# A change to a kernel

A Trainium2 kernel in raw Bass. Each change is traced through the code before it is run; then its result is given, and at the end why.

## The inputs

The reference program's inputs, by name, type and shape:

~~~text
x: float32 [16, 512, 256]
adj: float32 [16, 512, 512]
L0_gnn_Wv: float32 [256, 256]
L0_gnn_bv: float32 [256]
L0_gnn_aw: float32 [512, 1]
L0_gnn_ab: float32 [1]
L0_gnn_Wk: float32 [3, 256, 256]
L0_gnn_bk: float32 [3, 256]
L1_gnn_Wq_w: float32 [256, 256]
L1_gnn_Wq_b: float32 [256]
L1_gnn_Wk_w: float32 [256, 256]
L1_gnn_Wk_b: float32 [256]
L1_gnn_Wv_w: float32 [256, 256]
L1_gnn_Wv_b: float32 [256]
~~~

## The kernel

This version passes the check below. Parts that the changes do not touch are left out, as marked.

~~~python
# ... lines 1 to 8 stand in the diff
    ACT = mybir.ActivationFunctionType
    P = 128
    B, N, D = x.shape
    T = N // P
    C = D // P
    E = D + 2
    NEG_SLOPE = 0.2
# ... lines 16 to 19 left out
    ctx = ExitStack()
    with ctx:
        def sb(name, shape, dt=f32):
            return ctx.enter_context(nc.sbuf_tensor(name, shape, dt))
        def sem(name, n=None):
# ... lines 25 to 30 stand in the diff
        w_hi = sb("w_hi", [P, C, 2 * D + E], f32r)
        w_lo = sb("w_lo", [P, C, 2 * D + E], f32r)
        m_hi = sb("m_hi", [P, C, D], f32r)
        m_lo = sb("m_lo", [P, C, D], f32r)
        wv_hi = sb("wv_hi", [P, C, E], f32r)
        wv_lo = sb("wv_lo", [P, C, E], f32r)
        u0_bias = sb("u0_bias", [P, E])
        bv1_row = sb("bv1_row", [P, D])
        g_bias = sb("g_bias", [P, C])
# ... lines 40 to 42 left out
        xt = sb("xt", [P, 2, C, N])
        xt_hi = sb("xt_hi", [P, C, N], f32r)
        xt_lo = sb("xt_lo", [P, C, N], f32r)
        u0 = sb("u0", [P, 2, T, E])
        xw1 = sb("xw1", [P, T, D])
        y2_hi = sb("y2_hi", [P, T, E], f32r)
        y2_lo = sb("y2_lo", [P, T, D], f32r)
        sj_slope = sb("sj_slope", [P, T])
        alpha = sb("alpha", [P, T, N])
        e2 = sb("e2", [P, 2, N])
        alpha_hi = sb("alpha_hi", [P, 2, T, N], f32r)
        alpha_lo = sb("alpha_lo", [P, 2, T, N], f32r)
        y1 = sb("y1", [P, 2, D])
        y1_hi = sb("y1_hi", [P, T, D], f32r)
        y1_lo = sb("y1_lo", [P, T, D], f32r)
        sum0 = sb("sum0", [P, T])
        inv0 = sb("inv0", [P, T])
        h = sb("h", [P, 2, D])
        x1 = sb("x1", [P, T, D])
        x1_bv = sb("x1_bv", [P, T, D])
        x1t_hi = sb("x1t_hi", [P, C, N], f32r)
        x1t_lo = sb("x1t_lo", [P, C, N], f32r)
        g_hi = sb("g_hi", [P, C, N], f32r)
        g_lo = sb("g_lo", [P, C, N], f32r)
        v_hi = sb("v_hi", [P, T, E], f32r)
        v_lo = sb("v_lo", [P, T, D], f32r)
        gamma = sb("gamma", [P, T])
        p_hi = sb("p_hi", [P, T, N], f32r)
        p_lo = sb("p_lo", [P, T, N], f32r)
# ... lines 72 to 84 left out
        out_sb = shared[:, 2048:3072].rearrange("p (t d) -> p t d", t=T)
        p_full = shared[:, 3072:5120].rearrange("p (t n) -> p t n", t=T)
        w_raw = shared[:, 0:2 * (2 * D + E)].rearrange("p (c n) -> p c n", c=C)
        at = 2 * (2 * D + E)
        def stage(n):
            nonlocal at
# ... lines 91 to 97 stand in the diff
        bv0_row = stage(D)
        bq_b = stage(D)
# ... lines 100 to 110 stand in the diff
        XW12 = [ps[6], ps[1], ps[3], ps[4]]
        XW0S = [ps[0], ps[2], ps[7], ps[5]]
        SI = ps[7]
        TY1 = [ps[6], ps[0], ps[1], ps[2]]
        PV = [ps[3], ps[6], ps[4], ps[5]]
# ... lines 116 to 128 stand in the diff
        scores_done, x1t_done = sem("scores_done"), sem("x1t_done")
        g_done, v_done = sem("g_done"), sem("v_done")
        xw1_ready, y2_hi_ready, y1_hi_ready = sem("xw1_ready"), sem("y2_hi_ready"), sem("y1_hi_ready")
        exps_ready, x1_ready, out_ready = sem("exps_ready"), sem("x1_ready"), sem("out_ready")
        p_exp_ready, p_hi_ready = sem("p_exp_ready"), sem("p_hi_ready")
        x1t_hi_ready, g_hi_ready, v_hi_ready = sem("x1t_hi_ready"), sem("g_hi_ready"), sem("v_hi_ready")
        u0_ready, y2_lo_ready, sj_slope_ready = sem("u0_ready"), sem("y2_lo_ready"), sem("sj_slope_ready")
        sum0_ready, inv0_ready = sem("sum0_ready"), sem("inv0_ready")
        y1_ready, y1_lo_ready = sem("y1_ready"), sem("y1_lo_ready")
        max_ready, alpha_ready = sem("max_ready"), sem("alpha_ready")
        p_ready, p_lo_ready = sem("p_ready"), sem("p_lo_ready")
# ... lines 140 to 143 left out
        xt_hi_ready, xt_lo_ready = sem("xt_hi_ready"), sem("xt_lo_ready")
        alpha_hi_ready, alpha_lo_ready = sem("alpha_hi_ready"), sem("alpha_lo_ready")
# ... lines 146 to 148 left out
        passed = sem("passed")
        block = ctx.enter_context(nc.Block())
        class Step:
# ... lines 152 to 157 left out
            def tile(self, k, t):
                n = T * (self.it + k) + t + 1
                if self.pair is None:
                    return n
                return self.value(n, lambda: self.pair * (2 * T) + n)
            def chunk(self, k, c):
                return self.tile(k, (c + 1) * (T // 2) - 1)
            def done(self, k):
                return self.tile(k, T - 1)
            def loads(self, k):
                n = 16 * ((self.it + k) // 2 + 1)
                if self.pair is None:
                    return n
                return self.value(("loads", n), lambda: self.pair * 16 + n)
            def stores(self, k):
                n = 16 * (self.it + k + 1)
                if self.pair is None:
                    return n
# ... lines 176 to 181 stand in the diff
                return self.it + k if self.pair is None else self.pair * 2 + (self.it + k)
        def steps(eng, step, first):
            for it in range(first, FIRST_LOOPED):
                step(Step(eng, None, it, {}))
            with eng.Fori(1, PAIRS + 1) as pair:
                values = {}
                step(Step(eng, pair, 0, values))
                step(Step(eng, pair, 1, values))
            for it in range(LAST_LOOPED + 1, B + 1):
                step(Step(eng, None, it, {}))
# ... lines 192 to 199 stand in the diff
                sp.dma_start(dst, src).then_inc(semaphore, 16)
            def load_xt(slot, graph):
                load(xt[:, slot, :, :], x_t[graph].rearrange("(p c) n -> p c n", c=C), xt_loaded[slot])
            def load_x(slot, graph):
                load(x_sb[:, slot, :, :], x[graph].rearrange("(p t) d -> p t d", t=T), x_loaded[slot])
# ... lines 205 to 208 left out
            load(w_raw[:, :, D:2 * D], w0_all[2].rearrange("(p c) n -> p c n", c=C), w12_loaded)
            load(wv0_raw, wv0.rearrange("(p c) n -> p c n", c=C), wa_loaded)
            load(aw_row, aw.to_broadcast([P, 2 * D]), wa_loaded)
            load(bv0_row, bv0.to_broadcast([P, D]), wa_loaded)
            load(ab_col, ab.to_broadcast([P, 1]), wa_loaded)
# ... lines 214 to 222 stand in the diff
            load(bq_b, bq_row.to_broadcast([P, D]), w1_loaded)
            load(bk_b, bk_row.to_broadcast([P, D]), w1_loaded)
            load(bv1_row[:, :], bv1.to_broadcast([P, D]), w1_loaded)
            load_x(0, 0)
            load_adj(1, 1)
            load_x(1, 1)
            def step(at):
                if at.live(0) and at.live(2):
                    wait(sp, xt_lo_ready, at.done(0))
# ... lines 232 to 238 stand in the diff
                if at.live(0) and at.live(2):
# ... lines 240 to 246 stand in the diff
                for n, (stationary, moving) in enumerate(terms):
                    width = moving.shape[-1]
                    last = pe.matmul(dst[:, 0:width], stationary, moving,
                                     start=(n == 0), stop=(n == len(terms) - 1))
                return last
            def nodes(t):
                return slice(t * P, (t + 1) * P)
            def scores(at):
                wait(pe, g_lo_ready, at.done(0))
                for t in range(T):
                    if t == T - 1:
                        wait(pe, v_lo_ready, at.done(0))
                    product(SCORES[t], [
# ... lines 260 to 292 stand in the diff
                        last0s.then_inc(w0s_done, 1)
            def si_rows(at):
                wait(pe, u0_ready, at.done(2))
                for t in range(T):
                    column = u0[:, at.slot(2), t, D + 1:D + 2]
# ... lines 298 to 322 stand in the diff
                    for t in range(T):
# ... lines 324 to 329 stand in the diff
                        if cc == 0 and c == 1 and at.live(0):
                            wait(pe, r2_ready, at.tile(0, 0))
                        terms = ((m_hi, x1t_hi), (m_hi, x1t_lo), (m_lo, x1t_hi))
                        for n, (s, m) in enumerate(terms):
                            last = pe.matmul(G[c][:, :], s[:, cc, nodes(c)], m[:, cc, :],
                                             start=(cc == 0 and n == 0), stop=(cc == C - 1 and n == 2))
                        if cc == C - 1:
                            last.then_inc(g_done, T // C)
            def v_product(at):
                for t in range(T):
# ... lines 340 to 347 stand in the diff
                        (s[:, c, nodes(t)], m[:, c, :])
# ... lines 349 to 401 stand in the diff
            def step(at):
                s0, s1, s2 = at.slot(0), at.slot(1), at.slot(2)
                def exp_p(t):
                    wait(act, scores_done, at.tile(0, t))
                    wait(act, gamma_ready, at.tile(0, t))
                    wait(act, p_lo_ready, at.tile(-1, t))
                    act.activation(p_full[:, t, :], SCORES[t][:, :], ACT.Exp,
                                   bias=gamma[:, t:t + 1]).then_inc(p_exp_ready, 1)
# ... lines 410 to 423 left out
                if at.live(1):
                    for t in range(T):
                        wait(act, y1_ready, at.tile(1, t))
                        if t == 0:
                            wait(act, ty1_done, at.done(0))
                        act.activation(y1_hi[:, t, :], y1[:, t % 2, :], ACT.Copy).then_inc(y1_hi_ready, 1)
                def xw_tile(t):
# ... lines 431 to 442 stand in the diff
                            wait(act, out_stored, at.stores(-2))
                        if t % 2 == 0:
# ... lines 445 to 452 stand in the diff
                        if t == 0:
                            wait(act, si_done, at.done(2))
                            wait(act, sj_slope_ready, at.done(2))
                        wait(act, alpha_lo_ready, at.tile(1, t))
# ... lines 457 to 461 left out
                        act.activation(e2[:, t % 2, :], SI[:, :], ACT.Exp, scale=NEG_SLOPE,
                                       bias=sj_slope[:, t:t + 1]).then_inc(exps_ready, 1)
                if at.live(0):
                    exps(0)
                if at.live(1):
                    for c in range(C):
                        wait(act, x1t_done, at.chunk(1, c))
                        if c == 0:
                            wait(act, scores_done, at.done(0))
# ... lines 471 to 480 stand in the diff
                                       bias=g_bias[:, c:c + 1]).then_inc(g_hi_ready, T // C)
                    for t in range(T):
                        wait(act, v_done, at.tile(1, t))
                        if t == 0:
                            wait(act, pv_done, at.done(0))
                        act.activation(v_hi[:, t, 0:D], V[t][:, 0:D], ACT.Copy).then_inc(v_hi_ready, 1)
# ... lines 487 to 489 left out
        def _(dve):
            def split_lo(dst, src, hi):
                return dve.tensor_tensor(dst, src, plain(hi), ALU.subtract)
# ... lines 493 to 497 left out
            w12, w0s = slice(0, 2 * D), slice(2 * D, 2 * D + E)
# ... lines 499 to 511 left out
            dve.wait_ge(w0s_split, 1)
            split_lo(w_lo[:, :, w0s], w_raw[:, :, w0s], w_hi[:, :, w0s]).then_inc(w0s_split, 1)
            dve.memset(u0_bias[:, D:E], 0.0).then_inc(setup_step, 1)
            dve.tensor_tensor(zc[:, 2:3], zc[:, 0:1], zc[:, 1:2], ALU.add).then_inc(setup_step, 1)
            dve.wait_ge(setup_step, len(wanted) + 3)
            dve.tensor_tensor(u0_bias[:, D:D + 1], zc[:, 2:3], ab_col, ALU.add).then_inc(setup_step, 1)
            dve.tensor_tensor(u0_bias[:, 0:D], u0_bias[:, 0:D], bk0_rows[:, 2 * D:3 * D], ALU.add).then_inc(setup_step, 1)
            layer0_steps = len(wanted) + 5
            dve.wait_ge(setup_step, layer0_steps)
# ... lines 521 to 537 stand in the diff
                    if at.live(0):
                        wait(dve, p_exp_ready, at.tile(0, t))
                        dve.tensor_tensor(p_full[:, t, :], p_full[:, t, :], adj[:, s0, t, :],
                                          ALU.mult).then_inc(p_ready, 1)
                def p_split(t):
                    if at.live(0):
                        wait(dve, p_hi_ready, at.tile(0, t))
                        split_lo(p_lo[:, t, :], p_full[:, t, :], p_hi[:, t, :]).then_inc(p_lo_ready, 1)
# ... lines 546 to 561 left out
                def y1_tile(t):
                    if at.live(1):
                        y1_sum(t)
                        y1_inv(t)
                        y1_full(t)
# ... lines 567 to 578 left out
                y1_tile(2)
                if at.live(1):
                    y1_split(1)
                y1_tile(3)
# ... lines 583 to 590 stand in the diff
                        dve.tensor_tensor(alpha[:, t, :], alpha[:, t, :], e2[:, t % 2, :], ALU.max).then_inc(max_ready, 1)
                def a_mul(t):
                    if at.live(2):
                        wait(dve, max_ready, at.tile(2, t))
                        if t == 0:
                            wait(dve, adj_loaded[s2], at.loads(2))
                        dve.tensor_tensor(alpha[:, t, :], alpha[:, t, :], adj[:, s2, t, :],
                                          ALU.mult).then_inc(alpha_ready, 1)
                def h_sum(t):
                    if at.live(1):
# ... lines 601 to 607 stand in the diff
                        wait(dve, h_ready, at.tile(1, t))
                        if t == 0:
                            wait(dve, x_loaded[s1], at.loads(1))
                        wait(dve, x1_ready, at.tile(0, t))
                        dve.scalar_tensor_tensor(r[:, t, :], h[:, t % 2, :], 0.0, x_sb[:, s1, t, :],
                                                 ALU.max, ALU.add).then_inc(r_ready, 1)
# ... lines 614 to 661 left out
                residual0(2)
                mean_var0(1)
                h_sum(3)
                stat0(2)
# ... lines 666 to 675 stand in the diff
                inverse1(0)
                residual1(0)
                stat1(0)
                if at.live(0):
# ... lines 680 to 682 left out
                mean_var1(0)
                if at.live(1):
                    for c in range(C):
                        wait(dve, x1t_hi_ready, at.chunk(1, c))
# ... lines 687 to 692 stand in the diff
                a_mul(0)
                mean_var1(1)
                stat1(2)
                a_max(1)
# ... lines 697 to 704 left out
                if at.live(1):
                    for c in range(C):
                        wait(dve, g_hi_ready, at.chunk(1, c))
                        dve.scalar_tensor_tensor(g_lo[:, c, :], G[c][:, :], g_bias[:, c:c + 1], plain(g_hi[:, c, :]),
                                                 ALU.add, ALU.subtract).then_inc(g_lo_ready, T // C)
                a_max(3)
                if at.live(1):
                    for t in range(T):
                        wait(dve, v_hi_ready, at.tile(1, t))
                        dve.tensor_tensor(gamma[:, t:t + 1], V[t][:, D:D + 1], gamma_bias[:, :], ALU.add).then_inc(gamma_ready, 1)
                        split_lo(v_lo[:, t, :], V[t][:, 0:D], v_hi[:, t, 0:D]).then_inc(v_lo_ready, 1)
                        if t == 0:
# ... lines 717 to 739 stand in the diff
            def hi(dst, src):
# ... lines 741 to 746 stand in the diff
            pool.affine_select(out=ident[:, :], in_=ident[:, :], compare_op=ALU.not_equal, fill=1.0, base=0,
                               pattern=[[-1, P]], channel_multiplier=1).then_inc(consts_made, 1)
            def inverse_deviation(at, k, pair, mv, mv_ready, var, var_ready, rstd, rstd_ready, read, tile):
                a, b = 2 * pair, 2 * pair + 2
                wait(pool, mv_ready, at.tile(k, b - 1))
                wait(pool, read, at.tile(k - 1, tile))
                pool.sem_inc(passed, 1)
                pool.tensor_scalar(var[:, a:b], mv[:, a:b, 1:2].rearrange("p t o -> p (t o)"), EPS, None,
                                   ALU.add).then_inc(var_ready, T // 2)
# ... lines 756 to 759 left out
            def layer1_scale(at, pair):
                inverse_deviation(at, -1, pair, mv1, mv1_ready, var1, var1_ready, rstd1, rstd1_ready, out_ready, T - 1)
                wait(pool, rstd1_ready, at.chunk(-1, pair))
                pool.sem_inc(passed, 1)
                for t in range(2 * pair, 2 * pair + 2):
# ... lines 765 to 782 stand in the diff
                pool.sem_inc(passed, 1)
                hi(alpha_hi[:, at.slot(1), t, :], alpha[:, t, :]).then_inc(alpha_hi_ready, 1)
                wait(pool, alpha_hi_ready, at.tile(1, t))
                pool.tensor_tensor(alpha_lo[:, at.slot(1), t, :], alpha[:, t, :], plain(alpha_hi[:, at.slot(1), t, :]),
# ... lines 787 to 803 stand in the diff
                        pool.tensor_tensor(x1_bv[:, t, :], x1[:, t, :], bv1_row[:, :], ALU.add).then_inc(x1_bv_ready, 1)
                if at.live(1):
                    layer0_scale(at, 0)
                    layer0_scale(at, 1)
            steps(pool, step, -2)
def kernel(**inputs):
# ... lines 810 to 815 left out
    B, N, D = x.shape
    x_t = x.reshape(B, 128, N // 128, D).transpose(0, 3, 2, 1).reshape(B, D, N)
    adj_t = adj.reshape(B, 128, N // 128, N).transpose(0, 3, 2, 1).reshape(B, N, N)
    arrays = {
        "x": x, "x_t": x_t, "adj_t": adj_t,
# ... lines 821 to 829 stand in the diff
    nc = _bacc.Bacc("TRN2", target_bir_lowering=False, num_devices=1)
    args = [nc.dram_tensor(k, v.shape, _mybir.dt.from_np(v.dtype), kind="ExternalInput").ap() for k, v in arrays.items()]
    args.append(nc.dram_tensor("out_dram", (B, N, D), _mybir.dt.float32, kind="ExternalOutput").ap())
    gnn_two_layer_kernel(nc, *args)
    r = _run(nc, [arrays], core_ids=[0])
    return r.results[0]["out_dram"]
~~~

## The check

Each version is built for the chip and then run in the instruction-level simulator with its race detector on. The run must end, and the outputs must be finite and agree with the reference within bounds. A version can fail by a data race, a semaphore race, a deadlock, NaN or inf, wrong values, a read of memory that it has not written, or a refusal by the build. The simulator fills memory that was never written with NaN and refuses most reads of bytes that still belong to an earlier tile.

## Change 1, to the kernel above

~~~diff
--- before.py
+++ after.py
@@ -1,8 +1,8 @@
 import concourse.bass as bass
 from concourse import mybir
 from contextlib import ExitStack
-def gnn_two_layer_kernel(nc, x, x_t, adj_t, w0_all, wv0, bv0, aw, ab, bk0, wq, wk, wv_t,
-                         bq_row, bk_row, bq_col, bk_col, bv1, out):
+def gnn_two_layer_kernel(nc, x, x_t, adj_t, w0_all, wv0, bv0, aw, ab, bk0, wq_bq, wk, wv_t,
+                         bq_row, bk_row, bk_col, bv1, out):
     f32 = mybir.dt.float32
     f32r = mybir.dt.float32r
     ALU = mybir.AluOpType
@@ -25,6 +25,8 @@
             if n is None:
                 return ctx.enter_context(nc.semaphore(name))
             return [ctx.enter_context(nc.semaphore(f"{name}_{t}")) for t in range(n)]
+        def plain(ap):
+            return ap.bitcast(f32)
         ident = sb("ident", [P, P])
         minus_half = sb("minus_half", [P, T])
         one_zero = sb("one_zero", [P, T, 2])
@@ -91,7 +93,7 @@
             at += n
             return shared[:, at - n:at]
         wv0_raw = stage(C * D).rearrange("p (c n) -> p c n", c=C)
-        wq_raw = stage(C * D).rearrange("p (c n) -> p c n", c=C)
+        wq_raw = stage(C * (D + 1)).rearrange("p (c n) -> p c n", c=C)
         wk_raw = stage(C * D).rearrange("p (c n) -> p c n", c=C)
         wvt_raw = stage(C * E).rearrange("p (c n) -> p c n", c=C)
         aw_row = stage(2 * D)
@@ -100,11 +102,11 @@
         bk_b = stage(D)
         ab_col = stage(1)
         zc = stage(4)
-        bq_c = stage(C)
         bk_c = stage(C)
         assert at <= 5 * T * D
         bk0_rows = x1_bv[:, :, :].rearrange("p t d -> p (t d)")[:, 0:3 * D]
         dots = p_hi[:, :, :].rearrange("p t n -> p (t n)").rearrange("p (s d) -> p s d", d=D)
+        m_raw = x1_bv[:, :, :].rearrange("p t d -> p (t d)")[:, 0:C * (D + 1)].rearrange("p (c n) -> p c n", c=C)
         ps = [ctx.enter_context(nc.psum_tensor(f"bank{i}", [P, N], f32)) for i in range(8)]
         SCORES = [ps[0], ps[1], ps[2], ps[7]]
         TY2 = [ps[3], ps[4], ps[5], ps[7]]
@@ -116,13 +118,20 @@
         X1T = [ps[0], ps[1]]
         G = [ps[2], ps[3]]
         V = [ps[6], ps[4], ps[5], ps[7]]
+        M = [ps[4], ps[5]]
+        def ty1_bank(at, t):
+            return TY2[t] if at.is_step(-1) else TY1[t]
+        def xw_banks(at, t):
+            n = t % 2 if at.is_step(-1) else t
+            return XW12[n], XW0S[n]
         w12_loaded, w0_loaded, wa_loaded = sem("w12_loaded"), sem("w0_loaded"), sem("wa_loaded")
         wqk_loaded, w1_loaded = sem("wqk_loaded"), sem("w1_loaded")
         adj_loaded, x_loaded, xt_loaded = sem("adj_loaded", 2), sem("x_loaded", 2), sem("xt_loaded", 2)
         out_stored = sem("out_stored")
         consts_made = sem("consts_made")
         w12_split, w0s_split = sem("w12_split"), sem("w0s_split")
-        m_done, m_split, setup_step = sem("m_done"), sem("m_split"), sem("setup_step")
+        m_done, m_copied, wk_bq_placed = sem("m_done"), sem("m_copied"), sem("wk_bq_placed")
+        w1_hi_made, w1_split, setup_step = sem("w1_hi_made"), sem("w1_split"), sem("setup_step")
         ones_made = sem("ones_made")
         w12_done, w0s_done, si_done = sem("w12_done"), sem("w0s_done"), sem("si_done")
         ty2_done, ty1_done, pv_done = sem("ty2_done"), sem("ty1_done"), sem("pv_done")
@@ -176,6 +185,8 @@
                 return self.value(("stores", n), lambda: self.pair * 32 + n)
             def live(self, k):
                 return self.pair is not None or 0 <= self.it + k < B
+            def is_step(self, it):
+                return self.pair is None and self.it == it
             def slot(self, k):
                 return (self.it + k) % 2
             def graph(self, k):
@@ -192,8 +203,6 @@
         def wait(eng, semaphore, count):
             if not isinstance(count, int) or count > 0:
                 eng.wait_ge(semaphore, count)
-        def plain(ap):
-            return ap.bitcast(f32)
         @block.sync
         def _(sp):
             def load(dst, src, semaphore):
@@ -214,9 +223,8 @@
             load(w_raw[:, :, 2 * D:3 * D], w0_all[0].rearrange("(p c) n -> p c n", c=C), w0_loaded)
             load(bk0_rows, bk0.to_broadcast([P, 3 * D]), w0_loaded)
             load_xt(1, 1)
-            load(wq_raw, wq.rearrange("(c p) n -> p c n", p=P), wqk_loaded)
+            load(wq_raw, wq_bq.rearrange("(c p) n -> p c n", p=P), wqk_loaded)
             load(wk_raw, wk.rearrange("(c p) n -> p c n", p=P), wqk_loaded)
-            load(bq_c, bq_col, wqk_loaded)
             load(bk_c, bk_col, wqk_loaded)
             load_adj(0, 0)
             load(wvt_raw[:, :, 0:D], wv_t.rearrange("(c p) n -> p c n", p=P), w1_loaded)
@@ -232,7 +240,13 @@
                     load_xt(at.slot(2), at.graph(2))
                     wait(sp, r_ready, at.tile(0, T - 1))
                     load_x(at.slot(2), at.graph(2))
-                if at.live(-1):
+                if at.is_step(B):
+                    rows = out[B - 1].rearrange("(p t) d -> p t d", t=T)
+                    for half in range(2):
+                        some = slice(half * T // 2, (half + 1) * T // 2)
+                        wait(sp, out_ready, at.chunk(-1, half))
+                        sp.dma_start(rows[:, some, :], out_sb[:, some, :]).then_inc(out_stored, 16)
+                elif at.live(-1):
                     wait(sp, out_ready, at.done(-1))
                     sp.dma_start(out[at.graph(-1)].rearrange("(p t) d -> p t d", t=T),
                                  out_sb).then_inc(out_stored, 16)
@@ -240,7 +254,7 @@
                     wait(sp, p_ready, at.tile(0, T - 1))
                     load_adj(at.slot(2), at.graph(2))
             steps(sp, step, 0)
-            sp.wait_ge(out_stored, 16 * B)
+            sp.wait_ge(out_stored, 16 * (B + 1))
         @block.tensor
         def _(pe):
             def product(dst, terms):
@@ -260,33 +274,51 @@
                         (s[:, c, nodes(t)], m[:, c, :])
                         for c in range(C) for s, m in ((g_hi, x1t_hi), (g_hi, x1t_lo), (g_lo, x1t_hi))
                     ]).then_inc(scores_done, 1)
-            def transition(at, dst, hi, lo, done, k):
-                a_hi, a_lo = alpha_hi[:, at.slot(k), :, :], alpha_lo[:, at.slot(k), :, :]
-                return product(dst, [
-                    term for j in range(T) for term in (
-                        (a_hi[:, j, done], hi[:, j, :]), (a_lo[:, j, done], hi[:, j, :]), (a_hi[:, j, done], lo[:, j, :]))
-                ])
+            def aggregate(dst, a_hi, a_lo, y_hi, y_lo, t, sources=range(T), arrive=None):
+                for j in sources:
+                    if arrive is not None:
+                        arrive(j)
+                    terms = ((a_hi, y_hi), (a_lo, y_hi), (a_hi, y_lo))
+                    for n, (a, y) in enumerate(terms):
+                        last = pe.matmul(dst[:, 0:y.shape[-1]], a[:, j, nodes(t)], y[:, j, :],
+                                         start=(j == 0 and n == 0), stop=(j == T - 1 and n == 2))
+                return last
             def ty2(at):
-                wait(pe, alpha_lo_ready, at.done(1))
+                def alpha_tile(j):
+                    wait(pe, alpha_lo_ready, at.tile(1, j))
                 wait(pe, y2_lo_ready, at.done(1))
+                a_hi, a_lo = alpha_hi[:, at.slot(1), :, :], alpha_lo[:, at.slot(1), :, :]
                 for t in range(T):
                     if t == T - 1:
-                        wait(pe, p_exp_ready, at.done(0))
-                    transition(at, TY2[t], y2_hi, y2_lo, nodes(t), 1).then_inc(ty2_done, 1)
+                        if at.live(0):
+                            wait(pe, p_exp_ready, at.done(0))
+                        else:
+                            wait(pe, exps_ready, at.done(1))
+                    elif at.is_step(-1) and t == 1:
+                        pe.wait_ge(m_copied, 3)
+                    aggregate(TY2[t], a_hi, a_lo, y2_hi, y2_lo, t,
+                              arrive=alpha_tile if t == 0 else None).then_inc(ty2_done, 1)
             def xw(at, tiles, parts=("w12", "w0s")):
+                x_hi, x_lo = (x1t_hi, x1t_lo) if at.is_step(-1) else (xt_hi, xt_lo)
                 if 0 in tiles:
                     wait(pe, xt_lo_ready, at.done(2))
                 for t in tiles:
-                    if t == 2:
+                    if at.is_step(-1):
+                        if t == 0:
+                            wait(pe, y2_lo_ready, at.tile(1, 1))
+                        elif t > 1:
+                            wait(pe, y2_lo_ready, at.tile(2, t - 2))
+                    elif t == 2:
                         wait(pe, y1_ready, at.done(1))
+                    to12, to0s = xw_banks(at, t)
                     passes = [(s[:, c, nodes(t)], w, c) for c in range(C)
-                              for s, w in ((xt_hi, w_hi), (xt_hi, w_lo), (xt_lo, w_hi))]
+                              for s, w in ((x_hi, w_hi), (x_hi, w_lo), (x_lo, w_hi))]
                     for n, (x_part, w_part, c) in enumerate(passes):
                         start, stop = n == 0, n == len(passes) - 1
                         if "w12" in parts:
-                            last12 = pe.matmul(XW12[t][:, :], x_part, w_part[:, c, 0:2 * D], start=start, stop=stop)
+                            last12 = pe.matmul(to12[:, :], x_part, w_part[:, c, 0:2 * D], start=start, stop=stop)
                         if "w0s" in parts:
-                            last0s = pe.matmul(XW0S[t][:, 0:E], x_part, w_part[:, c, 2 * D:2 * D + E], start=start, stop=stop)
+                            last0s = pe.matmul(to0s[:, 0:E], x_part, w_part[:, c, 2 * D:2 * D + E], start=start, stop=stop)
                     if "w12" in parts:
                         last12.then_inc(w12_done, 1)
                     if "w0s" in parts:
@@ -298,25 +330,27 @@
                     last = pe.transpose(SI[:, nodes(t)], column.to_broadcast([P, P]), ident[:, :])
                 last.then_inc(si_done, T)
             def ty1(at, t):
+                def y1_tile(j):
+                    wait(pe, y1_lo_ready, at.tile(1, j))
+                if t in (0, 2) and at.live(2) and not at.is_step(-1):
+                    wait(pe, y2_lo_ready, at.tile(2, t // 2))
+                aggregate(ty1_bank(at, t), alpha_hi[:, at.slot(1), :, :], alpha_lo[:, at.slot(1), :, :], y1_hi, y1_lo, t,
+                          arrive=y1_tile if t == 0 else None).then_inc(ty1_done, 1)
+            def pv(at, t, sources=range(T)):
+                def p_tile(j):
+                    wait(pe, p_lo_ready, at.tile(0, j))
                 if t == 0:
-                    wait(pe, y1_lo_ready, at.done(1))
-                if t in (0, 2) and at.live(2):
-                    wait(pe, y2_lo_ready, at.tile(2, t // 2))
-                transition(at, TY1[t], y1_hi, y1_lo, nodes(t), 1).then_inc(ty1_done, 1)
-            def pv(at, t):
-                if t == 0:
-                    wait(pe, p_lo_ready, at.done(0))
                     if at.live(2):
                         wait(pe, y2_lo_ready, at.tile(2, 2))
+                    elif at.live(1):
+                        wait(pe, y1_ready, at.tile(1, 0))
                 elif t == 1 and at.live(1):
                     wait(pe, h_ready, at.tile(1, 0))
                 elif t == 2 and at.live(2):
                     wait(pe, y2_lo_ready, at.done(2))
-                product(PV[t], [
-                    term for j in range(T) for term in (
-                        (p_hi[:, j, nodes(t)], v_hi[:, j, :]), (p_lo[:, j, nodes(t)], v_hi[:, j, :]),
-                        (p_hi[:, j, nodes(t)], v_lo[:, j, :]))
-                ]).then_inc(pv_done, 1)
+                last = aggregate(PV[t], p_hi, p_lo, v_hi, v_lo, t, sources, p_tile if t == 0 else None)
+                if T - 1 in sources:
+                    last.then_inc(pv_done, 1)
             def x1_transposes(at):
                 wait(pe, x1_ready, at.done(1))
                 for c in range(C):
@@ -324,6 +358,8 @@
                         last = pe.transpose(X1T[c][:, nodes(t)], x1[:, t, nodes(c)], ident[:, :])
                     last.then_inc(x1t_done, T // C)
             def g_product(at):
+                if at.is_step(-1):
+                    pe.wait_ge(w1_split, 1)
                 for cc in range(C):
                     wait(pe, x1t_lo_ready, at.chunk(1, cc))
                     for c in range(C):
@@ -340,8 +376,6 @@
                     if t < T - 1:
                         if at.live(0):
                             wait(pe, r2_ready, at.tile(0, t + 1))
-                        elif t == 1:
-                            wait(pe, y2_lo_ready, at.done(2))
                     elif at.live(2):
                         wait(pe, exps_ready, at.tile(2, T - 1))
                     product(V[t], [
@@ -349,53 +383,77 @@
                         for c in range(C) for s, m in ((x1t_hi, wv_hi), (x1t_hi, wv_lo), (x1t_lo, wv_hi))
                     ]).then_inc(v_done, 1)
             def step(at):
-                if at.it == -2 and at.pair is None:
+                if at.is_step(-2):
                     first_step(at)
                     return
-                ahead = at.it == -1 and at.pair is None
+                if at.is_step(-1):
+                    ahead_step(at)
+                    return
+                if not at.live(2):
+                    closing_step(at)
+                    return
+                scores(at)
+                ty2(at)
+                xw(at, (0, 1, 2))
+                for t in range(T):
+                    ty1(at, t)
+                xw(at, (3,))
+                pv(at, 0)
+                si_rows(at)
+                pv(at, 1)
+                x1_transposes(at)
+                pv(at, 2)
+                pv(at, 3)
+                g_product(at)
+                v_product(at)
+            def first_step(at):
+                pe.wait_ge(w12_split, 2)
+                xw(at, (0, 1), ("w12",))
+                pe.wait_ge(w0s_split, 2)
+                xw(at, range(T), ("w0s",))
+                xw(at, (2,), ("w12",))
+                pe.wait_ge(consts_made, 4)
+                si_rows(at)
+                xw(at, (3,), ("w12",))
+            def layer1_weights(at):
+                pe.wait_ge(wqk_loaded, 16 * 3)
+                pe.wait_ge(y2_lo_ready, T)
+                for c in range(C):
+                    product(M[c], [(wk_raw[:, o, nodes(c)], wq_raw[:, o, :]) for o in range(C)])
+                for c in range(C):
+                    last = product(M[0][:, E + c:E + c + 1], [(wq_raw[:, o, nodes(c)], bk_c[:, o:o + 1]) for o in range(C)])
+                last.then_inc(m_done, 1)
+            def ahead_step(at):
+                xw(at, (0,))
+                layer1_weights(at)
+                xw(at, (1,))
+                ty2(at)
+                for t in range(T):
+                    ty1(at, t)
+                xw(at, (2, 3))
+                x1_transposes(at)
+                si_rows(at)
+                g_product(at)
+                v_product(at)
+            def closing_step(at):
                 if at.live(0):
                     scores(at)
-                if ahead:
-                    pe.wait_ge(m_split, 1)
-                    xw(at, (0, 1))
                 if at.live(1):
                     ty2(at)
-                if at.live(2):
-                    xw(at, (2,) if ahead else (0, 1, 2))
-                if at.live(1):
+                    pv(at, 0)
                     for t in range(T):
                         ty1(at, t)
-                if at.live(2):
-                    xw(at, (3,))
-                if at.live(0):
-                    pv(at, 0)
-                if at.live(2):
-                    si_rows(at)
-                if at.live(0):
                     pv(at, 1)
-                if at.live(1):
+                    pv(at, 2)
                     x1_transposes(at)
-                if at.live(0):
-                    pv(at, 2)
                     pv(at, 3)
-                if at.live(1):
                     g_product(at)
                     v_product(at)
-            def first_step(at):
-                pe.wait_ge(w12_split, 2)
-                xw(at, range(T), ("w12",))
-                pe.wait_ge(w0s_split, 2)
-                xw(at, range(T), ("w0s",))
-                pe.wait_ge(consts_made, 4)
-                si_rows(at)
-                pe.wait_ge(wqk_loaded, 16 * 4)
-                pe.wait_ge(y2_lo_ready, T)
-                for c in range(C):
-                    product(ps[c], [(wk_raw[:, o, nodes(c)], wq_raw[:, o, :]) for o in range(C)])
-                    product(ps[2][:, c:c + 1], [(wq_raw[:, o, nodes(c)], bk_c[:, o:o + 1]) for o in range(C)])
-                    last = product(ps[2][:, C + c:C + c + 1],
-                                   [(wk_raw[:, o, nodes(c)], bq_c[:, o:o + 1]) for o in range(C)])
-                last.then_inc(m_done, 1)
+                elif at.live(0):
+                    for sources in (range(T - 1), range(T - 1, T)):
+                        for t in range(T - 1):
+                            pv(at, t, sources)
+                    pv(at, T - 1)
             steps(pe, step, -2)
         @block.scalar
         def _(act):
@@ -431,12 +489,14 @@
                     wait(act, w12_done, at.tile(2, t))
                     if t == 0:
                         wait(act, y1_ready, at.done(1))
-                    act.activation(xw1[:, t, :], XW12[t][:, 0:D], ACT.Copy).then_inc(xw1_ready, 1)
-                    act.activation(y2_hi[:, t, 0:D], XW12[t][:, D:2 * D], ACT.Copy).then_inc(y2_hi_ready, 1)
+                    act.activation(xw1[:, t, :], xw_banks(at, t)[0][:, 0:D], ACT.Copy).then_inc(xw1_ready, 1)
+                    act.activation(y2_hi[:, t, 0:D], xw_banks(at, t)[0][:, D:2 * D], ACT.Copy).then_inc(y2_hi_ready, 1)
                 if at.live(2):
                     xw_tile(0)
                     xw_tile(1)
                     xw_tile(2)
+                    if at.is_step(-1):
+                        xw_tile(3)
                 if at.live(-1):
                     for t in range(T):
                         if t == 0:
@@ -445,8 +505,9 @@
                             wait(act, shift1_ready, at.chunk(-1, t // 2))
                         norm = act.activation(out_sb[:, t, :], r2[:, t, :], ACT.Identity,
                                               scale=rstd1[:, t:t + 1], bias=shift1[:, t:t + 1])
-                    norm.then_inc(out_ready, T)
-                if at.live(2):
+                        if t % 2 == 1:
+                            norm.then_inc(out_ready, T // 2)
+                if at.live(0) and at.live(2):
                     xw_tile(3)
                 def exps(t):
                     if at.live(2):
@@ -471,10 +532,19 @@
                         act.activation(x1t_hi[:, c, :], X1T[c][:, :], ACT.Copy).then_inc(x1t_hi_ready, T // C)
                 if not at.live(0):
                     exps(0)
+                if at.is_step(-2):
+                    xw_tile(3)
                 exps(1)
                 exps(2)
                 exps(3)
-                if at.live(1):
+                if at.is_step(-2):
+                    act.wait_ge(m_done, 1)
+                    act.activation(g_bias[:, :], M[0][:, E:E + C], ACT.Copy).then_inc(m_copied, 1)
+                    for c in range(C):
+                        act.activation(m_raw[:, c, :], M[c][:, 0:D + 1], ACT.Copy).then_inc(m_copied, 1)
+                if at.live(1):
+                    if at.is_step(-1):
+                        act.wait_ge(m_copied, 3)
                     for c in range(C):
                         wait(act, g_done, at.chunk(1, c))
                         act.activation(g_hi[:, c, :], G[c][:, :], ACT.Identity,
@@ -521,17 +591,24 @@
             dve.wait_ge(consts_made, 4)
             dve.tensor_copy(y2_hi[:, :, D:E], one_zero[:, :, :]).then_inc(ones_made, 1)
             dve.tensor_copy(v_hi[:, :, D:E], one_zero[:, :, :]).then_inc(ones_made, 1)
+            def u0_tile(at, t):
+                wait(dve, w0s_done, at.tile(2, t))
+                dve.tensor_tensor(u0[:, at.slot(2), t, :], xw_banks(at, t)[1][:, 0:E], u0_bias[:, :],
+                                  ALU.add).then_inc(u0_ready, 1)
+            def y2_lo_tile(at, t):
+                wait(dve, y2_hi_ready, at.tile(2, t))
+                split_lo(y2_lo[:, t, :], xw_banks(at, t)[0][:, D:2 * D], y2_hi[:, t, 0:D]).then_inc(y2_lo_ready, 1)
+            def sj_slopes(at):
+                wait(dve, u0_ready, at.done(2))
+                wait(dve, exps_ready, at.done(1))
+                dve.tensor_scalar(sj_slope[:, :], u0[:, at.slot(2), :, D:D + 1].rearrange("p t o -> p (t o)"),
+                                  NEG_SLOPE, None, ALU.mult).then_inc(sj_slope_ready, T)
             def xw_steps(at, tiles):
                 for t in tiles:
-                    wait(dve, w0s_done, at.tile(2, t))
-                    dve.tensor_tensor(u0[:, at.slot(2), t, :], XW0S[t][:, 0:E], u0_bias[:, :], ALU.add).then_inc(u0_ready, 1)
-                    wait(dve, y2_hi_ready, at.tile(2, t))
-                    split_lo(y2_lo[:, t, :], XW12[t][:, D:2 * D], y2_hi[:, t, 0:D]).then_inc(y2_lo_ready, 1)
+                    u0_tile(at, t)
+                    y2_lo_tile(at, t)
                 if T - 1 in tiles:
-                    wait(dve, u0_ready, at.done(2))
-                    wait(dve, exps_ready, at.done(1))
-                    dve.tensor_scalar(sj_slope[:, :], u0[:, at.slot(2), :, D:D + 1].rearrange("p t o -> p (t o)"),
-                                      NEG_SLOPE, None, ALU.mult).then_inc(sj_slope_ready, T)
+                    sj_slopes(at)
             def step(at):
                 s0, s1, s2 = at.slot(0), at.slot(1), at.slot(2)
                 def p_mul(t):
@@ -583,8 +660,15 @@
                 if at.live(1):
                     y1_split(2)
                     y1_split(3)
-                if at.live(2):
-                    xw_steps(at, (0, 1, 2))
+                if at.is_step(-2):
+                    y2_lo_tile(at, 0)
+                    y2_lo_tile(at, 1)
+                    for t in range(T):
+                        u0_tile(at, t)
+                    sj_slopes(at)
+                    y2_lo_tile(at, 2)
+                elif at.live(2):
+                    xw_steps(at, (0, 1) if at.is_step(-1) else (0, 1, 2))
                 def a_max(t):
                     if at.live(2):
                         wait(dve, exps_ready, at.tile(2, t))
@@ -601,7 +685,7 @@
                         wait(dve, ty1_done, at.tile(1, t))
                         other, k = (t - 2, 1) if t >= 2 else (t + 2, 0)
                         wait(dve, r_ready, at.tile(k, other))
-                        dve.scalar_tensor_tensor(h[:, t % 2, :], TY1[t][:, 0:D], inv0[:, t:t + 1], u0[:, s1, t, 0:D],
+                        dve.scalar_tensor_tensor(h[:, t % 2, :], ty1_bank(at, t)[:, 0:D], inv0[:, t:t + 1], u0[:, s1, t, 0:D],
                                                  ALU.mult, ALU.add).then_inc(h_ready, 1)
                 def residual0(t):
                     if at.live(1):
@@ -666,10 +750,12 @@
                 residual0(3)
                 mean_var0(2)
                 stat0(3)
+                if at.is_step(-1):
+                    xw_steps(at, (2,))
                 norm0(0)
                 mean_var0(3)
                 norm0(1)
-                if at.live(2):
+                if at.live(2) and not at.is_step(-2):
                     xw_steps(at, (3,))
                 norm0(2)
                 norm0(3)
@@ -687,6 +773,8 @@
                         split_lo(x1t_lo[:, c, :], X1T[c][:, :], x1t_hi[:, c, :]).then_inc(x1t_lo_ready, T // C)
                 if not at.live(0):
                     a_max(0)
+                if at.is_step(-2):
+                    y2_lo_tile(at, 3)
                 inverse1(2)
                 stat1(1)
                 residual1(2)
@@ -717,23 +805,11 @@
                             a_mul(3)
                 else:
                     a_mul(3)
-                if at.it == -2 and at.pair is None:
-                    dve.wait_ge(m_done, 1)
+                if at.is_step(-2):
                     dve.wait_ge(w1_loaded, 16 * 4)
-                    dve.tensor_copy(g_bias[:, :], ps[2][:, 0:C]).then_inc(setup_step, 1)
-                    for c in range(C):
-                        dve.tensor_copy(wvt_raw[:, c, D:D + 1], ps[2][:, C + c:C + c + 1]).then_inc(setup_step, 1)
-                        dve.memset(wvt_raw[:, c, D + 1:E], 0.0).then_inc(setup_step, 1)
-                        dve.tensor_copy(m_hi[:, c, :], ps[c][:, 0:D]).then_inc(setup_step, 1)
-                    dve.wait_ge(setup_step, layer0_steps + 1 + 3 * C)
-                    dve.tensor_copy(wv_hi[:, :, :], wvt_raw).then_inc(setup_step, 1)
                     dve.scalar_tensor_tensor(dots[:, 6, :], bq_b, 1.0, bk_b, ALU.mult, ALU.mult,
                                              accum_out=gamma_bias[:, :]).then_inc(setup_step, 1)
-                    for c in range(C):
-                        split_lo(m_lo[:, c, :], ps[c][:, 0:D], m_hi[:, c, :]).then_inc(setup_step, 1)
-                    dve.wait_ge(setup_step, layer0_steps + 1 + 3 * C + 2 + C)
-                    split_lo(wv_lo[:, :, :], wvt_raw, wv_hi[:, :, :]).then_inc(m_split, 1)
-                    dve.wait_ge(m_split, 1)
+                    dve.wait_ge(setup_step, layer0_steps + 1)
             steps(dve, step, -2)
         @block.gpsimd
         def _(pool):
@@ -741,6 +817,7 @@
                 return pool.tensor_scalar(dst, src, 1.0, 0.0, ALU.mult, ALU.add)
             pool.memset(ident[:, :], 0.0).then_inc(consts_made, 1)
             pool.memset(minus_half[:, :], -0.5).then_inc(consts_made, 1)
+            pool.memset(wvt_raw[:, :, D + 1:E], 0.0)
             pool.memset(one_zero[:, :, 0:1], 1.0)
             pool.memset(one_zero[:, :, 1:2], 0.0).then_inc(consts_made, 1)
             pool.wait_ge(consts_made, 3)
@@ -765,18 +842,33 @@
                     last = pool.tensor_scalar(shift1[:, t:t + 1], mv1[:, t, 0:1], rstd1[:, t:t + 1], -1.0,
                                               ALU.mult, ALU.mult)
                 last.then_inc(shift1_ready, T // 2)
-            def xt_split(at, k):
+            def xt_split(at):
+                x_hi, x_lo = (x1t_hi, x1t_lo) if at.is_step(-1) else (xt_hi, xt_lo)
+                wait(pool, xt_loaded[at.slot(2)], at.loads(2))
+                if at.is_step(-1):
+                    wait(pool, xt_lo_ready, at.done(1))
+                else:
+                    wait(pool, w0s_done, at.done(1))
+                pool.sem_inc(passed, 1)
                 for c in range(C):
-                    if c == 0:
-                        wait(pool, xt_loaded[at.slot(k)], at.loads(k))
-                        wait(pool, w0s_done, at.done(k - 1))
-                        pool.sem_inc(passed, 1)
-                    split = hi(xt_hi[:, c, :], xt[:, at.slot(k), c, :])
+                    split = hi(x_hi[:, c, :], xt[:, at.slot(2), c, :])
                 split.then_inc(xt_hi_ready, T)
-                wait(pool, xt_hi_ready, at.done(k))
+                wait(pool, xt_hi_ready, at.done(2))
                 for c in range(C):
-                    split = pool.tensor_tensor(xt_lo[:, c, :], xt[:, at.slot(k), c, :], plain(xt_hi[:, c, :]), ALU.subtract)
+                    split = pool.tensor_tensor(x_lo[:, c, :], xt[:, at.slot(2), c, :], plain(x_hi[:, c, :]), ALU.subtract)
                 split.then_inc(xt_lo_ready, T)
+            def weights1_split():
+                pool.wait_ge(m_copied, 3)
+                pool.wait_ge(w1_loaded, 16 * 4)
+                pool.sem_inc(passed, 1)
+                hi(wvt_raw[:, :, D:D + 1], m_raw[:, :, D:D + 1]).then_inc(wk_bq_placed, 1)
+                hi(m_hi[:, :, :], m_raw[:, :, 0:D])
+                pool.wait_ge(wk_bq_placed, 1)
+                pool.sem_inc(passed, 1)
+                hi(wv_hi[:, :, :], wvt_raw).then_inc(w1_hi_made, 1)
+                pool.wait_ge(w1_hi_made, 1)
+                pool.tensor_tensor(m_lo[:, :, :], m_raw[:, :, 0:D], plain(m_hi[:, :, :]), ALU.subtract)
+                pool.tensor_tensor(wv_lo[:, :, :], wvt_raw, plain(wv_hi[:, :, :]), ALU.subtract).then_inc(w1_split, 1)
             def alpha_split(at, t):
                 wait(pool, alpha_ready, at.tile(1, t))
                 wait(pool, ty1_done, at.done(-1))
@@ -787,17 +879,18 @@
                                    ALU.subtract).then_inc(alpha_lo_ready, 1)
             def step(at):
                 if at.live(2) and not (at.pair is None and at.it == -2):
-                    xt_split(at, 2)
+                    xt_split(at)
                 if at.live(1):
                     for t in range(T):
                         alpha_split(at, t)
+                if at.is_step(-1):
+                    weights1_split()
                 if at.live(-1):
                     layer1_scale(at, 0)
                     layer1_scale(at, 1)
                 if at.live(0):
-                    if at.it == 0 and at.pair is None:
-                        pool.wait_ge(w1_loaded, 16 * 4)
-                        pool.wait_ge(m_split, 1)
+                    if at.is_step(0):
+                        pool.wait_ge(w1_split, 1)
                     for t in range(T):
                         wait(pool, x1_ready, at.tile(0, t))
                         wait(pool, r2_ready, at.tile(-1, t))
@@ -821,9 +914,9 @@
         "w0_all": a["L0_gnn_Wk"], "wv0": a["L0_gnn_Wv"],
         "bv0": a["L0_gnn_bv"].reshape(1, -1), "aw": a["L0_gnn_aw"].reshape(1, -1),
         "ab": a["L0_gnn_ab"].reshape(1, 1), "bk0": a["L0_gnn_bk"].reshape(1, -1),
-        "wq": a["L1_gnn_Wq_w"], "wk": a["L1_gnn_Wk_w"], "wv_t": a["L1_gnn_Wv_w"].T,
+        "wq_bq": _np.concatenate([a["L1_gnn_Wq_w"], a["L1_gnn_Wq_b"].reshape(-1, 1)], axis=1), "wk": a["L1_gnn_Wk_w"], "wv_t": a["L1_gnn_Wv_w"].T,
         "bq_row": a["L1_gnn_Wq_b"].reshape(1, -1), "bk_row": a["L1_gnn_Wk_b"].reshape(1, -1),
-        "bq_col": a["L1_gnn_Wq_b"].reshape(-1, 128).T, "bk_col": a["L1_gnn_Wk_b"].reshape(-1, 128).T,
+        "bk_col": a["L1_gnn_Wk_b"].reshape(-1, 128).T,
         "bv1": a["L1_gnn_Wv_b"].reshape(1, -1),
     }
     arrays = {f"in_{k}_dram": _np.ascontiguousarray(v) for k, v in arrays.items()}
~~~

### Trace

1. Hunks in order.
   - Arguments: `wq_bq` replaces `wq`, and `bq_col` goes.
   - Staging: `wq_raw` has D+1 columns. `m_raw` aliases `x1_bv`.
   - Banks: `M` = banks 4 and 5. `ty1_bank` and `xw_banks` remap step -1.
   - Semaphores: `m_copied`, `wk_bq_placed`, `w1_hi_made` and `w1_split` replace `m_split`.
   - SP: three `wqk_loaded` loads; the last store is split in two.
   - PE: `aggregate` waits per source tile. First, ahead and closing steps are reordered, and the step -1 xt split goes to `x1t_hi/x1t_lo`.
   - ACT: `xw_tile(3)` moves, `out_ready` rises by halves, and M is copied out.
   - DVE: `y2_lo` and `u0` are reordered in step -2, xw tiles in step -1.
   - Pool: `wvt_raw` memset, `weights1_split`, and a new wait in `xt_split`.
   - Host: Wq and its bias are concatenated.

2. Staging. `out_sb` and `p_full` imply T*D=1024 and T*N=2048, so D=256, T=4, C=2, E=258. `w_raw` ends at 1540, `wv0_raw` 2052, `wq_raw` 2566, `wk_raw` 3078, `wvt_raw` 3594, `aw_row` 4106, `bv0_row` 4362, `bq_b` 4618, `bk_b` 4874, `ab_col` 4875, `zc` 4879, `bk_c` 4881, within 5120. `wk_raw` now crosses into `p_full` at 3072. `exp_p` first writes there in step 0, after `scores_done`, behind PE's own reads. `wvt_raw` is read last before `w1_split`, which `g_product` awaits ahead of those scores. Closed.

3. Does `m_raw` overwrite live `bk0_rows`? ACT writes it after `m_done`, and PE first waited `y2_lo_ready` 4. DVE reaches that increment only after `dve.wait_ge(setup_step, layer0_steps)`, which covers the `u0_bias` add. Pool's later `x1_bv` write follows `pool.wait_ge(w1_split, 1)`. Both ends are ordered.

4. Step -2.
   - PE does w12 tiles 0,1 (banks 6,1), all w0s (0,2,7,5), w12 tile 2 (3), SI (7), then w12 tile 3 (4).
   - ACT copies 0,1,2, then `exps(0)`, then tile 3.
   - DVE does `y2_lo` 0,1, then `u0` 0..3, slopes, and `y2_lo` 2. After `a_max(0)` comes `y2_lo` 3.
   - Deadlock? `exps(0)` needs SI, issued before tile 3. `y2_lo` 3 needs `xw_tile(3)`, issued right after `exps(0)`. SI over bank 7 waits `u0_ready` 4. No cycle.

5. Ahead step, M.
   - `xt_lo_ready` 8 comes from Pool, which waited `at.done(1)` = 4 and writes `x1t_*`, so tile 3's reads of `xt_hi` are untouched.
   - Tile 0 writes banks 6 and 0 after `y2_lo_ready` 2 and the `u0_ready` 4 waited in `si_rows`.
   - `wqk_loaded` 48 equals three loads of 16. M in banks 4,5 follows `y2_lo_ready` 4, covering bank 4, and `u0_ready` 4 covers bank 5.
   - M[0] holds columns 0..256 and then 258, 259. A later start clears only written bits, not data (the Trainium skill, "PSUM — Partial Sum Buffer"). The earlier group is finished, so its values remain.
   - Column 256 is Wk^T bq, and 258.. is Wq^T bk, matching the removed products.

6. ACT waits `m_done` at the end of step -2, while PE produces it in step -1. Can that loop? Beside the `wqk_loaded` 48, PE there needs only Pool's xt split and `y2_lo` 4, neither of which needs a later ACT instruction. `weights1_split` follows `m_copied` 3. PE's `ty2` tile 1 waits `m_copied` 3 before reusing bank 4. No cycle.

7. TY1 reuses TY2 banks 3,4,5,7 in step -1. Tile 0 starts after `y1_lo_ready` 1, so DVE has finished y1 tile 0 from bank 3. Before tile 1, the j=3 wait makes it 4, covering banks 4,5,7. `h_sum` reads through the same `ty1_bank`.

8. xw tiles 2,3 of step -1 reuse banks 6,0 and 1,2. The waits are `y2_lo_ready` 5 and 6. DVE runs `u0_tile(t)` before `y2_lo_tile(t)`, and ACT's two copies precede `y2_hi_ready`. Writing `y2_hi` waits `y1_ready` 4, so `ty2` has read the older value. Closed.

9. Transposes into banks 0,1 wait `x1_ready` 4. DVE performs xw 2 before `norm0(0)` and xw 3 before `norm0(2)`, so those reads are over. SI in bank 7 follows `h_sum(3)` by the same chain. ACT overwrites `x1t_hi` after `x1t_done`, behind PE's xw reads. G uses banks 2,3 (`u0_ready` 8, `h_sum(0)`). V uses 6,4,5, free by the same chain, and 7 after `exps_ready` 8. The removed `y2_lo_ready` wait is therefore covered.

10. `weights1_split`: who writes `wvt_raw` columns 0:D, D and D+1? The DMA (`w1_loaded` 64, four loads), the first `hi`, and the startup memset respectively. The startup memset precedes `consts_made` 3, and `wk_bq_placed` guards column D. `m_hi` has no increment, but `w1_hi_made` is on a later Pool instruction. The Trainium skill, "GPSIMD Engine Reference", says completion needs all eight cores, and each core takes its share in sequence. So m_hi is complete before `m_lo`. Elementwise Pool operands are all in SBUF. `w1_split` is on the last one and PE waits for it. ACT's own `g_bias` read waits `m_copied` 3.

11. Middle step: `ty2` begins bank 3 after scores' `g_lo_ready` wait. The y1, p and alpha tiles are each awaited at j before use, and every later t follows all four. In `pv(0)`, bank 3 still waits `y2_lo` tile 2.

12. Closing B-2: `pv(0)` waits `y1_ready` tile 0 for bank 3. TY1 takes 6,0,1,2, freed by `v_lo_ready` and `p_exp_ready`; `pv(1)` waits `h_ready`. `pv(0)` now precedes `ty1`: do p splits depend on h? The full DVE order is in left-out lines, but none of the printed p waits needs `ty1_done`. `x1_transposes` still precedes `pv(3)`, so nothing previously early becomes late.

13. Closing B-1: tiles 0..2 accumulate j=0..2 in banks 3,6,4, then j=3. Start occurs only at j=0, in separate banks, so no group clears another. The second visit calls `p_tile(3)`. `pv_done` rises in order 1..4.

14. Stores: step B waits 4(B-1)+2 and 4B. ACT increments 2 after odd t. The DMAs read disjoint halves, and the DMA total is (B-1)+2 = B+1, matching the final wait. ACT's `stores(-2)` = 16(B-1) is met before either half is issued.

15. Host dictionary order matches the signature; `wq_bq` is [D, D+1], as `wq_raw` expects. DVE's final count is `layer0_steps + 1`, one increment.

16. No fault was found. The riskiest new access is PE writing TY1 over TY2 banks in step -1, closed by `wait(pe, y1_lo_ready, at.tile(1, j))`. The remaining doubt is the unseen DVE ordering and setup lines. The forecast is a pass.

Verdict before the run: it passes the check (chance of passing: 82 in 100).

### Result

The version passed the check.

## Why change 1 passed

A near version failed with a semaphore race:

~~~text
SemaphoreRace: Pool (I-3940) increments semaphore 166:xt_hi_ready from 4 to 8 and is not ordered after DVE (I-2567)'s wait for it >= 4, which can be met by DVE (I-2566) (incremented it to 4) and also by this update: on hardware the wait may pass after either.
~~~

From that version to this one:

~~~diff
--- before.py
+++ after.py
@@ -846,5 +846,7 @@
                 x_hi, x_lo = (x1t_hi, x1t_lo) if at.is_step(-1) else (xt_hi, xt_lo)
                 wait(pool, xt_loaded[at.slot(2)], at.loads(2))
-                if not at.is_step(-1):
+                if at.is_step(-1):
+                    wait(pool, xt_lo_ready, at.done(1))
+                else:
                     wait(pool, w0s_done, at.done(1))
                 pool.sem_inc(passed, 1)
~~~

The likeliest place to break is the start of `xt_split` in step -1. There, Pool splits the second graph into `x1t_hi`/`x1t_lo`, so the data does not collide with `xt_hi`. The semaphore `xt_hi_ready` is still shared, though. The message shows DVE (I-2566) taking it to 4, DVE (I-2567) waiting for >= 4, and Pool (I-3940) raising it from 4 to 8.

In the near version, step -1 skipped the `w0s_done` wait and put nothing in its place. Pool's increment by T = 4 could then meet DVE's wait in place of DVE's own. The deciding rule is this: an increment that a wait does not count but that could meet it must be ordered after that wait or after the increments that the wait counts.

This version adds `wait(pool, xt_lo_ready, at.done(1))`. At it = -1, that count is 4·(-1+1)+4 = 4. The first graph's low split, which raises `xt_lo_ready` to 4, stands in left-out lines. It likely follows I-2567 on DVE, as it needs the high half. Pool's increment therefore comes after DVE's wait.

In the other steps, `wait(pool, w0s_done, at.done(1))` gives the order: PE's w0s products come after its own `xt_lo_ready` wait. The kernel before the change also waited on `w0s_done` in step -1. How the near version behaves on a chip was not run.

The trace in hindsight. Step 5 comes nearest: it recounts the new wait as 4, but uses it only for buffers and never asks who else increments `xt_hi_ready`. Step 16 names the TY1 bank reuse as riskiest and misses this semaphore.

Step 2 is false in "`wk_raw` now crosses into `p_full` at 3072": with the old `wq_raw` it already ended at 3076. Now it ends at 3078.

Step 12 is false in "nothing previously early becomes late": in that closing step, `pv(0)` now precedes all four `ty1` calls and `pv(2)` precedes `x1_transposes`.

Steps 12 and 16 lean on left-out DVE order. The pass settles, for the simulator, the doubts about deadlock and setup lines.

To carry over. When a change lets one engine start a split earlier into a different buffer but keeps the same ready semaphore, check that its increment is ordered after every other engine's wait on the earlier count, or after the increments which that wait counts, not only that the data does not overlap.
